# A change to a kernel

A Trainium2 kernel in raw Bass. Each change is traced through the code before it is run; then its result is given, and at the end why.

## The inputs

The reference program's inputs, by name, type and shape:

~~~text
x: float32 [4, 256, 256]
fside_BxS2xS2_0: float32 [4, 256, 256]
ctx_1024: float32 [4, 256, 128]
L0_attn_Wq: float32 [256, 256]
L0_attn_bq: float32 [256]
L0_attn_Wk: float32 [64, 256]
L0_attn_bk: float32 [64]
L0_attn_Wv: float32 [64, 256]
L0_attn_bv: float32 [64]
L0_attn_Wo: float32 [256, 256]
L0_attn_bo: float32 [256]
L0_attn_q_gain: float32 [16]
L0_ffn_w1: float32 [1024, 256]
L0_ffn_b1: float32 [1024]
L0_ffn_w2: float32 [256, 1024]
L0_ffn_b2: float32 [256]
L1_attn_Wq: float32 [256, 256]
L1_attn_Wkv_down: float32 [64, 256]
L1_attn_Wk_up: float32 [256, 64]
L1_attn_Wv_up: float32 [256, 64]
L1_attn_Wo: float32 [256, 256]
L1_xattn_Wq: float32 [128, 128]
L1_xattn_bq: float32 [128]
L1_xattn_Wk: float32 [128, 128]
L1_xattn_bk: float32 [128]
L1_ffn_gate_w: float32 [8, 256]
L1_ffn_w1: float32 [8, 352, 256]
L1_ffn_w2: float32 [8, 256, 176]
~~~

## The kernel

This version passes the check below. Parts that the changes do not touch are left out, as marked.

~~~python
import concourse.bass as bass
from concourse import mybir
from contextlib import ExitStack
def post_ln_decoder_two_layers(nc: bass.Bass, t: dict, out: bass.AP):
    F32 = mybir.dt.float32
    BF16 = mybir.dt.bfloat16
    F32R = mybir.dt.float32r
    I32 = mybir.dt.int32
    ALU = mybir.AluOpType
    ACT = mybir.ActivationFunctionType
    X = mybir.AxisListType.X
    P = 128
    B, S, D = t["x"].shape
    TT = B * S // P
    DC = D // P
    H, HD = 16, 16
    KV0 = t["L0_attn_Wk"].shape[0] // HD
# ... lines 18 to 23 left out
    VW = 2 * HD
    FF = t["L0_ffn_w1"].shape[0]
    FCH = FF // P
    LAT = t["L1_attn_Wkv_down"].shape[0]
    CX = t["ctx_1024"].shape[2]
# ... lines 29 to 36 left out
    MAGIC = 12582912.0
    RSQRT_SEED = 0x5F3759DF
    with ExitStack() as ctx:
# ... lines 40 to 43 left out
        PS = ctx.enter_context(nc.psum_tensor("PS", [P, 8, 512], F32))
        def bank(i, cols=512, off=0, rows=P):
            return PS[0:rows, i, off:off + cols]
        def bank16(i, cols=1024, off=0, rows=P):
# ... lines 48 to 50 left out
        xT = sb("xT", [P, DC, B * S])
        ident = sb("ident", [P, P])
        ident16 = sb("ident16", [P, P], BF16)
        ones = sb("ones", [P, P])
# ... lines 55 to 63 left out
        wqkvT = sb("wqkvT", [P, DC, D + 2 * KV0 * HD])
        woT = [sb("woT0", [P, DC, D]), sb("woT1", [P, DC, D])]
        bqkv = sb("bqkv", [P, D + 2 * KV0 * HD])
        bo = sb("bo", [P, D])
        gain = sb("gain", [P, H])
# ... lines 69 to 81 left out
        V1 = sb("V1", [P, TT, H, VW])
        PT = sb("PT", [P, 2, 3 * 512])
        on = sb("on", [P, 2, 2, D])
        OT = sb("OT", [P, 2, DC, S])
        qss = sb("qss", [P, 4 * (H + KV0)])
        qrs = sb("qrs", [P, 4 * (H + KV0)])
        qnt = sb("qnt", [P, 4 * (H + KV0)])
        mx = sb("mx", [P, 2, 2, H])
        mxr = sb("mxr", [P, 2, 2, H])
        mst = sb("mst", [P, 2, 2, 3, H], BF16)
        mT = sb("mT", [3 * H, 2, S], BF16)
# ... lines 93 to 112 left out
        def carve(off, shape, dt=F32):
# ... lines 114 to 134 left out
        def words_of(a, off, shape):
# ... lines 136 to 139 left out
            return a[:, off:off + n].rearrange(
                f"p ({' '.join(names)}) -> p {' '.join(names)}", **{names[i]: shape[i + 1] for i in range(len(shape) - 1)})
        V1_words = V1[:, :, :, :].rearrange("p a b c -> p (a b c)")
# ... lines 143 to 145 left out
        Kh = carve(8192, [P, B, H, S], BF16)
        qst = carve(16384, [P, 2, 2 * H * STK], BF16)
        kst = carve(19456, [P, 2, 2 * H * STK], BF16)
        Kh0 = carve(8192, [P, B, KV0, S], BF16)
        kst0 = carve(19456, [P, 2, 2 * KV0 * STK], BF16)
# ... lines 151 to 157 stand in the diff
        latT = xb[0:LAT, 0:4, :].rearrange("p a b -> p (a b)")
        f_nat = carve(10240, [P, B, 2, D])
        c_nat = carve(12288, [P, B, 2, CX])
        w1n = carve(13312, [P, FCH, D])
        w1t = carve(15360, [P, FCH, D], BF16)
# ... lines 163 to 209 left out
        w_loaded = {k: sem(f"{k}_loaded") for k in
                    ("ident", "const", "tables", "l0", "wo0", "f", "c", "w1", "w2", "l1", "xw", "gate", "m1", "m2")}
        qkv_bias_loaded = sem("qkv_bias_loaded")
        bias_loaded = sem("bias_loaded")
        ones_set = sem("ones_set")
# ... lines 215 to 235 left out
        xb_ready = sem("xb_ready")
        stored = sem("stored")
        abs_sum = sem("abs_sum")
        abs_tot = sem("abs_tot")
        thr_ready = sem("thr_ready")
# ... lines 241 to 248 stand in the diff
              "xw2", "nat2", "q32b", "q16b", "qtr2", "qT2", "wtr2", "wbc2")}
        Fs = {k: sem(f"f_{k}") for k in ("up", "gelu", "parts", "down")}
        Xs = {k: sem(f"x_{k}") for k in ("proj", "qk", "en", "mx", "exp", "norm", "tr", "attT")}
        Ms = {k: sem(f"m_{k}") for k in ("logit", "lg", "exp", "comb", "ctr", "GB", "gu", "sg", "um", "am", "high", "parts")}
        x_low = sem("x_low_part")
        x_low0 = sem("x_low_part_of_pair0")
        mw2_low = sem("mw2_low_part")
        G = []
        def group(srcs, dst, rows, cols, half, need):
            G.append((srcs, dst, rows, cols, half, need))
        for dc in range(DC):
            group([wq0n[:, r, dc * P:(dc + 1) * P] for r in range(3)], wqkvT[:, dc, :], P, 384, False, "l0")
        group([wo0n[:, r, dc * P:(dc + 1) * P] for dc in range(DC) for r in range(2)],
              woT[0][:, :, :].rearrange("p a b -> p (a b)"), P, 512, False, "wo0")
        NG0 = len(G)
# ... lines 264 to 284 left out
        NGM = len(G)
        for dc in range(DC):
            for gu in range(2):
                for c0 in range(0, EC, 4):
                    n = min(4, EC - c0)
                    group([m1n[:, gu, c, dc * P:(dc + 1) * P] for c in range(c0, c0 + n)],
                          [m[dc][:, gu, c0 * P:(c0 + n) * P] for m in (mw1H, mw1L)], P, n * P, False, "m1")
        NG2 = len(G)
        for c0 in range(0, EC, 2):
            n = min(2, EC - c0)
# ... lines 295 to 301 stand in the diff
            bank_ = k % 2 if k in BESIDE else 2 + k % 2 if k >= NG2 else k % 4
            eng_ = "act" if k >= NG2 else "dve" if k in BESIDE or k % 2 else "act"
            before = [j for j in range(k) if PLAN[j][0] == bank_]
            PLAN.append((bank_, eng_, 1 + sum(p[1] == eng_ for p in PLAN), before[-1] if before else None))
        def copied_out(eng, upto):
# ... lines 307 to 310 left out
        def pe_groups(pe, lo, hi):
            for k in range(lo, hi):
                srcs, dst, rows, cols, half, need = G[k]
                if need in ("t1", "t2"):
                    pe.wait_ge(tern_ready, int(need[1]))
                else:
                    pe.wait_ge(w_loaded[need], LOADS[need])
                bk, _, _, prev = PLAN[k]
# ... lines 319 to 326 left out
        def evac_groups(eng, copy, lo, hi, name):
            for k in range(lo, hi):
                srcs, dst, rows, cols, half, need = G[k]
                if PLAN[k][1] == name:
                    eng.wait_ge(wt_done, k + 1)
                    src = (bank16 if half else bank)(PLAN[k][0], cols, 0, rows)
                    if need == "m2":
                        copy(dst[0], src)
                        dst = dst[2]
                    copy(dst, src).then_inc(wt_act if name == "act" else wt_dve, 1)
# ... lines 337 to 358 left out
        def beside(L, step, g):
            lo, hi = (NG0, NGM) if L == 0 else (NGM, NG2)
# ... lines 361 to 372 left out
        def late_loads(sp):
            w = w_loaded
            sp.wait_ge(A[0]["stk_tr"], B * TG[0])
# ... lines 376 to 383 left out
        def expert_up_loads(sp, lo, hi):
            for e in range(lo, hi):
                for gu in range(2):
                    src = t["L1_ffn_w1"][e, gu * EI:(gu + 1) * EI, :].rearrange("(i c) d -> i c d", c=EC)
                    sp.dma_start(m1n[e * IB:(e + 1) * IB, gu, :, :], src).then_inc(w_loaded["m1"], 16)
        def expert_down_loads(sp):
            for r in range(2):
                sp.dma_start(m2n[:, r, :].rearrange("p (e i) -> p e i", e=E), t["L1_ffn_w2"][:, r * P:(r + 1) * P, :].rearrange("e h i -> h e i")).then_inc(w_loaded["m2"], 16)
        def mrow_dmas(sp, L, b):
            sp.wait_ge(A[L]["mT"], b + 1)
            for k in range(3):
                sp.dma_start(Qh[MROW + k:MROW + k + 1, b, :, :],
                             mT[k * H:(k + 1) * H, b % 2, :]).then_inc(A[L]["mrow"], 16)
# ... lines 397 to 399 left out
        K_SLOTS = {"hi": (1, 6, 2), "mid": (2, 5, 2), "lo": (0, 1, 1)}
        def stack_buffer(L, slot, which):
            buf = qst if which == "q" else (kst0 if L == 0 else kst)
            return buf[:, slot % 2, :]
        def stack(L, u, which, part):
            nh = H if which == "q" else KVH[L]
            if L == 0:
                rows = stack_buffer(0, u, which)[:, 0:2 * nh * STK]
                nh = 2 * nh
            else:
                rows = stack_buffer(1, u // 2, which)[:, (u % 2) * nh * STK:(u % 2 + 1) * nh * STK]
# ... lines 411 to 419 stand in the diff
        def remainder(L, u, which):
            nh = (2 * H if which == "q" else 2 * KVH[0]) if L == 0 else H
            o = 0 if which == "q" else 2 * H * HD
            return rem[:, u % 2, o:o + nh * HD].rearrange("p (h d) -> p h d", d=HD)
        def stack_views(L, u, part):
            res_ = []
            for which in "qk":
                dst = stack(L, u, which, part)
                src = remainder(L, u, which)
                n = dst.shape[2]
                res_.append((src.unsqueeze(2).to_broadcast([P, dst.shape[1], n, HD]), dst))
            return res_
        def tr_groups(L, b):
            gs = []
            for which, nh, dst in (("k", KVH[L], Kh0 if L == 0 else Kh), ("q", H, Qh)):
                buf = stack_buffer(L, b, which)[:, 0:2 * nh * STK].rearrange("p (t h s) -> p t h s", t=2, h=nh)
                for g in range(nh // HG):
                    srcs = [buf[:, half, h, :] for h in range(HG * g, HG * g + HG) for half in range(2)]
                    gs.append((srcs, dst[0:STK, b, HG * g:HG * g + HG, :].rearrange("p a b -> p (a b)")))
            return gs
# ... lines 440 to 446 stand in the diff
        bias_b1 = sem("b1_loaded")
        y_ready = sem("y_ready")
        def quant_transposes(pe, b):
            pe.wait_ge(Q["q16"], b + 1)
# ... lines 451 to 468 left out
        def _(sp):
            w = w_loaded
            xv = t["x"].rearrange("b (h p) d -> p (b h) d", p=P)
            sp.dma_start(ident[:, :], t["ident"]).then_inc(w["ident"], 16)
# ... lines 473 to 478 left out
            sp.dma_start(masks[:, :, :], t["masks"].bitcast(BF16)).then_inc(w["tables"], 16)
            sp.dma_start(order[:, :], t["order"]).then_inc(w["tables"], 16)
            sp.dma_start(bo[:, :], t["L0_attn_bo"].partition_broadcast(P)).then_inc(bias_loaded, 16)
            sp.dma_start(b2[:, :], t["L0_ffn_b2"].partition_broadcast(P)).then_inc(bias_loaded, 16)
            sp.dma_start(xbias[:, 0:1], t["L1_xattn_bq"].unsqueeze(1)).then_inc(bias_loaded, 16)
            sp.dma_start(xbias[:, 1:2], t["L1_xattn_bk"].unsqueeze(1)).then_inc(bias_loaded, 16)
# ... lines 485 to 489 left out
            sp.wait_ge(A[1]["stk_tr"], B * TG[1])
            sp.wait_ge(A[1]["lo"], TT)
# ... lines 492 to 504 left out
        def _(pool):
            w = w_loaded
            count = {}
            def alone(ins, signal=p_step):
                count[signal.name] = count.get(signal.name, 0) + 1
                ins.then_inc(signal, 1)
# ... lines 511 to 544 left out
            for n in range(B * NG):
                pool.wait_ge(A[0]["pT"], 3 * n + 2)
# ... lines 547 to 549 left out
                pool.wait_ge(A[0]["pT"], 3 * n + 3)
# ... lines 551 to 565 left out
            for b in range(B):
                for k in range(2):
                    ins = pool.tensor_scalar(xP[:, b, k, :], xP[:, b, k, :], xsm[:, b, k:k + 1], None, ALU.mult)
                ins.then_inc(Xs["norm"], 1)
# ... lines 570 to 593 left out
            inverse_deviations(5, 0)
            inverse_deviations(5, 2)
        @block.scalar
        def _(act):
            w = w_loaded
# ... lines 599 to 605 stand in the diff
                return nc.scalar.activation(dst, src, ACT.Copy)
            def evac_xT(stage, lo=0, hi=B):
                for b in range(lo, hi):
                    act.wait_ge(xtr_done, turned(stage, b))
                    if stage in xH:
                        copy(xH[stage][:, :, b * S:(b + 1) * S], bank(xT_bank(stage, b)).rearrange("p (c s) -> p c s", c=DC))
                    copy(xT[:, :, b * S:(b + 1) * S], bank(xT_bank(stage, b)).rearrange("p (c s) -> p c s", c=DC))\
# ... lines 613 to 619 left out
                                         accum_out=tsum[:, k:k + 1]).then_inc(abs_sum, 1)
            def attn_front(L):
                a = A[L]
                def latents(n):
                    act.wait_ge(a["lat"], n + 1)
# ... lines 625 to 649 stand in the diff
                        hi_part(L, u)
                    if b > 0:
                        evac_stacks(L, b - 1)
                    for u in (2 * b, 2 * b + 1):
                        mid_part(L, u)
# ... lines 655 to 657 left out
                evac_stacks(L, B - 1)
            def evac_stacks(L, b):
                a = A[L]
                for g in range(TG[L]):
                    n = b * TG[L] + g
                    if stack_evac(L, n)[0] == "act":
                        act.wait_ge(a["stk_tr"], n + 1)
                        copy(tr_groups(L, b)[g][1], bank16(4 + n % 4, 1024, 0, STK)).then_inc(a["ev_act"], 1)
            def mid_part(L, u):
                a = A[L]
                act.wait_ge(a["rem"], u + 1)
                for src, dst in stack_views(L, u, "mid"):
                    last = copy(dst, src)
                last.then_inc(a["mid"], 1)
            def hi_part(L, u):
                a = A[L]
                act.wait_ge(a["sq"], u + 1) if L == 0 else act.wait_ge(a["proj"], u + 1)
                b = u if L == 0 else u // 2
                if b >= 2:
                    act.wait_ge(a["stk_tr"], (b - 1) * TG[L])
                for which in "qk":
                    dst = stack(L, u, which, "hi")
                    src = part_source(L, u, which)
                    if L == 0:
                        nh = H if which == "q" else KVH[0]
                        for half in range(2):
                            last = copy(dst[:, half * nh:(half + 1) * nh],
                                        src[:, half].unsqueeze(2).to_broadcast([P, nh, 3, HD]))
                    else:
                        last = copy(dst, src.unsqueeze(2).to_broadcast([P, H, 3, HD]))
                last.then_inc(a["hi"], 1)
            def copy_outputs(L, j):
                a = A[L]
                act.wait_ge(a["av"], j + 1)
                if j >= 2:
                    act.wait_ge(a["ot2"], j - 1)
                copy(OS[:, j % 2, :], bank(output_bank(j), S)).then_inc(a["os"], 1)
            def copy_OT(L, b):
                a = A[L]
                act.wait_ge(a["otr"], b + 1)
                copy(OT[:, b % 2, :, :].rearrange("p a b -> p (a b)"), bank(7)).then_inc(a["OT"], 1)
            def exponentials(L, n, j):
                a = A[L]
                act.wait_ge(a["sT"], 3 * n + j + 1)
                if n >= 2 and j == 0:
                    act.wait_ge(a["av"], n - 1)
                nc.scalar.activation(PT[:, n % 2, 512 * j:512 * (j + 1)], bank(3 + j), ACT.Exp, scale=NEG_SCALE)\
                    .then_inc(a["pT"], 1)
            def attn_back(L):
                a = A[L]
                for step in range(STEPS):
                    for g in range(NG):
# ... lines 710 to 716 left out
                        if g == 0 and 1 <= step <= B:
                            act.wait_ge(a["mtr"], step)
                            if step >= 3:
                                act.wait_ge(a["mrow"], 48 * (step - 2))
                            copy(mT[:, (step - 1) % 2, :], bank16(7, S, 0, 3 * H)).then_inc(a["mT"], 1)
# ... lines 722 to 733 left out
            for n in range(2):
                for k in range(2):
                    act.wait_ge(bias_loaded, 16 * 4)
                    act.wait_ge(Xs["proj"], 2 * n + k + 1)
                    nc.scalar.activation(xqk[:, k, n * 512:(n + 1) * 512], bank(4 + k), ACT.Identity,
                                         bias=xbias[:, k:k + 1]).then_inc(Xs["qk"], 1)
            evac_xT(1, 2, 4)
            for b in range(B):
                act.wait_ge(Xs["mx"], b + 1)
# ... lines 743 to 746 left out
            act.wait_ge(ones_set, 2)
            def integers(b):
# ... lines 749 to 752 left out
                for i in range(4):
                    ins = nc.scalar.activation(q32[:, b % 2, i, :], PS[:, k + i // 2, (i % 2) * D:(i % 2 + 1) * D], ACT.Identity,
                                               bias=roundup[:, 0:1], scale=rrq[:, b, i:i + 1])
                ins.then_inc(Q["q32"], 1)
            def copy_qT(b):
                act.wait_ge(Q["qtr"], b + 1)
                copy(qT[:, b].rearrange("p a b c -> p (a b c)"), bank16(4 + b % 2)).then_inc(Q["qT"], 1)
            def copy_row_scales(b):
# ... lines 761 to 763 left out
                copy(wbc[:, b % 2, :], bank(b % 2, D)).then_inc(Q["wbc"], 1)
# ... lines 765 to 785 left out
            for b in range(B):
                act.wait_ge(Q["atr"], b + 1)
                copy(aT[:, b, :], bank(2 + b % 2, S)).then_inc(Q["aT"], 1)
# ... lines 789 to 839 left out
            def high_part(n):
# ... lines 841 to 843 left out
                copy(amP[:, n % 3, 0, :], am[:, n % 2, :]).then_inc(Ms["high"], 1)
# ... lines 845 to 859 left out
        def _(dve):
            v = nc.vector
            steps = [0]
            def link(ins):
                steps[0] += 1
                ins.then_inc(v_step, 1)
                dve.wait_ge(v_step, steps[0])
# ... lines 867 to 881 left out
            def tile_stats(stage, b):
# ... lines 883 to 887 left out
                for i in range(2):
                    ins = v.bn_stats(stat[:, 2 * (b % 2) + i, :], r[:, b % 2, i, :])
                if b % 2:
                    link(ins)
            def norm_stats(stage, b):
# ... lines 893 to 895 left out
                for i in range(4):
                    ins = v.bn_aggr(mv[:, i, :], stat[:, i, :])
                ins.then_inc(variances, 1)
            def norm_apply(stage, b):
                r = sums_of(stage, b)
                dve.wait_ge(rstd_ready, normed(stage, b) // 2 + 1)
                for i in range(4):
                    ins = v.tensor_scalar(x[:, 2 * b + i, :], r[:, i // 2, i % 2, :], mv[:, i, 0:1], rstd[:, i:i + 1],
                                          ALU.subtract, ALU.mult)
                    if i % 2:
                        ins.then_inc(x_normed, 1)
# ... lines 907 to 909 left out
            def rem_part(L, u):
                a = A[L]
                if u >= 2:
                    dve.wait_ge(a["lo"], u - 1)
                dve.wait_ge(a["hi"], u + 1)
                for which in "qk":
                    hi = stack(L, u, which, "hi")[:, :, 0, :]
                    src = part_source(L, u, which)
                    dst = remainder(L, u, which)
                    if L == 0:
                        nh = H if which == "q" else KVH[0]
                        for half in range(2):
                            ins = v.tensor_tensor(dst[:, half * nh:(half + 1) * nh], src[:, half],
                                                  hi[:, half * nh:(half + 1) * nh], ALU.subtract)
                    else:
                        ins = v.tensor_tensor(dst, src, hi, ALU.subtract)
                ins.then_inc(a["rem"], 1)
            def lo_part(L, u):
                a = A[L]
                dve.wait_ge(a["mid"], u + 1)
                for which in "qk":
                    mid = stack(L, u, which, "mid")[:, :, 0, :]
                    ins = v.tensor_tensor(stack(L, u, which, "lo")[:, :, 0, :], remainder(L, u, which), mid, ALU.subtract)
                ins.then_inc(a["lo"], 1)
            def evac_stacks(L, b):
                a = A[L]
                for g in range(TG[L]):
                    n = b * TG[L] + g
                    if stack_evac(L, n)[0] == "dve":
                        dve.wait_ge(a["stk_tr"], n + 1)
                        v.tensor_copy(tr_groups(L, b)[g][1], bank16(4 + n % 4, 1024, 0, STK)).then_inc(a["ev_dve"], 1)
            def thresholds():
                for k in range(2):
                    dve.wait_ge(abs_tot, 1)
                    link(v.tensor_scalar(tthr[:, k, 0:1], bank(0, 1, k), 1.0 / (FF * D), 1e-8, ALU.mult, ALU.max))
                    link(v.tensor_scalar(tthr[:, k, 0:1], tthr[:, k, 0:1], 0.5, None, ALU.mult))
                    v.tensor_scalar(tthr[:, k, 1:2], tthr[:, k, 0:1], -1.0, None, ALU.mult).then_inc(thr_ready, 1)
            def ternary(k):
                wn, wt = ((w1n, w1t), (w2n, w2t))[k]
# ... lines 949 to 1016 stand in the diff
                            rem_part(L, u)
                            v.tensor_copy(V1[:, u, :, 0:HD],
                                          bank(2 * (u % 2) + 1, D).rearrange("p (h d) -> p h d", d=HD))\
                                .then_inc(a["v_ready"], 1)
                        if b >= 1:
                            evac_stacks(L, b - 1)
                        for u in (2 * b, 2 * b + 1):
                            lo_part(L, u)
                    evac_stacks(L, B - 1)
            def row_maxima(L, b, g, m, between):
                a = A[L]
                set_ = score_set(m)
                dve.wait_ge(a["smax"], 2 * m + 1)
                v.tensor_reduce(mx[:, b % 2, 0, HG * g:HG * g + HG],
                                bank(set_).rearrange("p (h s) -> p h s", h=HG), X, ALU.max).then_inc(a["mx"], 1)
                if between is not None:
                    divide_outputs(L, between)
                dve.wait_ge(a["smax"], 2 * m + 2)
                v.tensor_reduce(mx[:, b % 2, 1, HG * g:HG * g + HG],
                                PS[:, set_ + 1:set_ + 3, :].rearrange("p a (h s) -> p (a h) s", h=2), X, ALU.max)\
                    .then_inc(a["mx"], 1)
            def divide_outputs(L, j):
                a = A[L]
                b, g = j // NG, j % NG
                dve.wait_ge(a["ot2"], j + 1)
# ... lines 1042 to 1045 left out
                v.tensor_tensor(on[:, b % 2, :, HG * HD * g:HG * HD * (g + 1)]
                                .rearrange("p t (h d) -> p t h d", h=HG), o[:, :, :, 0:HD],
                                rsum[:, j % 2].unsqueeze(3).to_broadcast([P, 2, HG, HD]),
                                ALU.mult).then_inc(a["on"], 1)
            def channel_maxima(b):
                dve.wait_ge(xT_ready, turned(1, b))
                ins = v.tensor_reduce(amx[:, 0, b * DC:(b + 1) * DC], xT[:, :, b * S:(b + 1) * S], X, ALU.max,
# ... lines 1053 to 1075 left out
            def attn_back(L):
                a = A[L]
                for step in range(STEPS):
                    for g in range(NG):
                        n = (step - LAG) * NG + g
                        if step < B:
                            row_maxima(L, step, g, step * NG + g, n - 1 if n >= 1 else None)
                            if g == NG - 1:
                                k = step % 2
                                if step >= 2:
                                    dve.wait_ge(a["mtr"], step - 1)
                                dve.wait_ge(a["mx"], 2 * NG * (step + 1))
# ... lines 1088 to 1090 left out
                                v.tensor_tensor(mst[:, k, :, 2, :], mxr[:, k], mst[:, k, :, 1, :], ALU.subtract)\
                                    .then_inc(a["mst"], 1)
# ... lines 1093 to 1124 left out
            dve.wait_ge(ones_set, 3)
            attn_front(0)
            attn_back(0)
            for b in range(B):
                dve.wait_ge(Xs["en"], b + 1)
                v.tensor_reduce(xmx[:, b, :], bank(b).rearrange("p (t s) -> p t s", t=2), X, ALU.max,
                                negate=True).then_inc(Xs["mx"], 1)
            def smooth_scales(linear, n):
                link(v.tensor_scalar(amx[:, :, 0:n], amx[:, :, 0:n], Q_EPS, None, ALU.max))
                link(v.reciprocal(qs[:, 0, 0:n], amx[:, 1, 0:n]))
                v.tensor_tensor(qs[:, 0, 0:n], amx[:, 0, 0:n], qs[:, 0, 0:n], ALU.mult).then_inc(ratio_ready, 1)
                dve.wait_ge(root_ready, linear)
                link(v.reciprocal(qs[:, 0, 0:n], qs[:, 1, 0:n]))
            def row_scales(b, nat, ready=v_step):
                link(v.tensor_reduce(rsc[:, b, :], nat, X, ALU.max, apply_absolute_value=True))
                link(v.tensor_scalar(rsc[:, b, :], rsc[:, b, :], Q_EPS, 1.0 / 127.0, ALU.max, ALU.mult))
                ins = v.reciprocal(rrq[:, b, :], rsc[:, b, :])
                if ready is v_step:
                    link(ins)
                else:
                    ins.then_inc(ready, 1)
            def whole_numbers(b):
# ... lines 1147 to 1149 left out
                v.tensor_scalar(q16[:, b % 2], q32[:, b % 2], -MAGIC, None, ALU.add).then_inc(Q["q16"], 1)
# ... lines 1151 to 1153 left out
            for b in range(B):
                for c in range(DC):
                    j = b * DC + c
                    v.tensor_scalar(xw[:, b, 0, c, :], xT[:, c, b * S:(b + 1) * S], qs[:, 0, j:j + 1], None, ALU.mult)
                    ins = v.tensor_scalar(xw[:, b, 1, c, :], fT[:, b, c, :], qs[:, 1, j:j + 1], None, ALU.mult)
# ... lines 1159 to 1171 left out
            for b in range(B):
# ... lines 1173 to 1176 left out
                for i in range(2):
                    ins = v.scalar_tensor_tensor(hh[:, b % 2, i, :], bank(6 + b % 2, D, i * D), rsc[:, b, i:i + 1],
# ... lines 1179 to 1186 left out
            def round2(b):
# ... lines 1188 to 1192 left out
                for i in range(4):
                    ins = v.tensor_scalar(q32[:, b % 2, i, 0:CX], nat[:, i, :], rrq[:, b, i:i + 1], MAGIC, ALU.mult, ALU.add)
                ins.then_inc(Q["q32b"], 1)
            def quantised_residual(b):
                dve.wait_ge(y_ready, 4 * 1 + b + 1)
                dve.wait_ge(Q["wbc2"], b + 1)
                for i in range(2):
                    ins = v.scalar_tensor_tensor(y2[:, b % 2, i, :], bank(6 + b if b < 2 else b, D, i * D), rsc[:, b, i:i + 1],
# ... lines 1201 to 1213 left out
            for n in range(2 * FCH + 1):
# ... lines 1215 to 1230 left out
                if n in (FCH + 1, 2 * FCH):
                    b0 = 0 if n == FCH + 1 else 2
# ... lines 1233 to 1239 left out
            def router(pair, parts=(0, 1, 2)):
# ... lines 1241 to 1268 left out
                if 2 in parts:
# ... lines 1270 to 1274 left out
                    v.tensor_copy(combw[:, tl].rearrange("p t e i -> p (t e) i"),
                                  flat(gq_).unsqueeze(2).to_broadcast([P, 4 * E, IB])).then_inc(Ms["comb"], 1)
# ... lines 1277 to 1279 left out
            def gated(n):
# ... lines 1281 to 1285 left out
                v.tensor_tensor(um[:, n % 2, :], bank(2 * (n % 2) + 1), GB[:, blk * 512:(blk + 1) * 512],
                                ALU.mult).then_inc(Ms["um"], 1)
                dve.wait_ge(Ms["um"], n + 1)
                dve.wait_ge(Ms["sg"], n + 1)
                v.tensor_tensor(am[:, n % 2, :], sgm[:, n % 2, :], um[:, n % 2, :], ALU.mult).then_inc(Ms["am"], 1)
# ... lines 1291 to 1333 left out
        def _(pe):
            mm = nc.tensor.matmul
            def transpose_x(stage, lo=0, hi=B):
                for b in range(lo, hi):
# ... lines 1338 to 1355 left out
                    for c in range(DC):
                        for k in range(2):
                            last = nc.tensor.transpose(bank(xT_bank(stage, b), P, c * S + k * P),
                                                       x[:, 2 * b + k, c * P:(c + 1) * P], ident[:, :])
                    last.then_inc(xtr_done, 1)
            def context(b):
                pe.wait_ge(xT_ready, turned(4, b))
                if b >= 2:
                    pe.wait_ge(xT_ready, turned(4, 3))
                bk = b if b < 2 else 4 + b
                for k in range(2):
                    for c in range(DC):
# ... lines 1368 to 1373 stand in the diff
                    pe.wait_ge(xT_ready, turned(3, 2 * n + 1))
                    pe.wait_ge(out_read, 12 if n else 10)
                    for c in range(DC):
                        last = mm(bank(latent_bank(n), 512, 0, LAT), wdT[:, c, :], xT[:, c, n * 512:(n + 1) * 512],
                                  start=(c == 0), stop=(c == DC - 1))
                    last.then_inc(a["lat"], 1)
                if L == 1:
                    latents(0)
                def project_tile(tt):
# ... lines 1383 to 1393 stand in the diff
                        if tt >= 2:
                            pe.wait_ge(a["v_ready"], tt - 1)
                        for c in range(DC):
                            mm(bank(2 * k, D), xT[:, c, ts], wqT1[:, c, :], start=(c == 0), stop=(c == DC - 1))
                        mm(bank(2 * k, D, D), latT[:, ts], wupT[:, 0:D], start=True, stop=True)
                        last = mm(bank(2 * k + 1, D), latT[:, ts], wupT[:, D:2 * D], start=True, stop=True)
                    last.then_inc(a["proj"], 1)
# ... lines 1401 to 1409 stand in the diff
                        pe.wait_ge(abs_sum, k + 1)
                        last = mm(bank(0, 1, k), ones[:, :], tsum[:, k:k + 1], start=True, stop=True)
                    last.then_inc(abs_tot, 1)
                    stack_transposes(0, 2)
                    stack_transposes(0, 3)
# ... lines 1415 to 1426 left out
            def stack_transposes(L, b, lo=0, hi=None):
                a = A[L]
                pe.wait_ge(a["lo"], b + 1 if L == 0 else 2 * b + 2)
                for g, (srcs, dst) in list(enumerate(tr_groups(L, b)))[lo:hi]:
# ... lines 1431 to 1433 left out
                    elif n == 1 and L == 1:
                        pe.wait_ge(a["lat_ready"], 2)
                    if n >= 4:
                        who, count = stack_evac(L, n - 4)
                        pe.wait_ge(a["ev_" + who], count)
                    for i, s_ in enumerate(srcs):
                        last = nc.tensor.transpose(bank16(4 + n % 4, P, i * P, STK), s_, ident16[:, :])
                    last.then_inc(a["stk_tr"], 1)
            def attn_back(L):
# ... lines 1443 to 1448 left out
                for n in range(last_n - 3, last_n + 1):
                    who, count = stack_evac(L, n)
                    pe.wait_ge(a["ev_" + who], count)
# ... lines 1452 to 1459 left out
                def max_scores(b, g, m, between):
                    set_ = score_set(m)
                    if m >= 2 * NG:
                        pe.wait_ge(a["mx"], 2 * m - 1)
                    elif m >= 2:
                        pe.wait_ge(a["mx"], 2 * (m - 1))
# ... lines 1466 to 1472 left out
                    last.then_inc(a["smax"], 1)
                    if between is not None:
                        output_rows(between)
                    if m >= 2 * NG:
                        pe.wait_ge(a["mx"], 2 * m)
                    for j in range(2):
                        bk = set_ + 1 + j
# ... lines 1480 to 1488 left out
                    last.then_inc(a["smax"], 1)
                def exp_scores(b, g, n):
                    R = STK + 3
                    if n == 0:
                        pe.wait_ge(a["mx"], 2 * (LAG * NG - 1))
                    for j in range(2):
                        bk = 3 + j
                        if n >= 1:
                            pe.wait_ge(a["pT"], 3 * (n - 1) + j + 1)
# ... lines 1498 to 1503 left out
                        last.then_inc(a["sT"], 1)
                    if n >= 1:
                        pe.wait_ge(a["pT"], 3 * n)
# ... lines 1507 to 1512 left out
                    last.then_inc(a["sT"], 1)
                def values(j):
                    b, g = j // NG, j % NG
                    pe.wait_ge(a["pT"], 3 * (j + 1))
                    if causal:
                        pe.wait_ge(kept, 2 * (j + 1))
                    if j > LAG * NG:
                        pe.wait_ge(a["on"], j - 1)
                    elif j == LAG * NG:
                        pe.wait_ge(a["mx"], 2 * B * NG)
                    elif j >= 1:
                        pe.wait_ge(a["on"], j)
# ... lines 1525 to 1533 left out
                    last.then_inc(a["av"], 1)
                def output_rows(j):
                    pe.wait_ge(a["os"], j + 1)
                    for k in range(2):
                        last = nc.tensor.transpose(bank(output_bank(j), P, S + k * P), OS[:, j % 2, k * P:(k + 1) * P], ident[:, :])
                    last.then_inc(a["ot2"], 1)
                def transpose_maxima(b):
                    pe.wait_ge(a["mst"], b + 1)
                    if b >= LAG + 1:
                        pe.wait_ge(out_read, 12 * L + b - LAG)
                    elif b >= 1:
                        pe.wait_ge(a["mT"], b)
# ... lines 1546 to 1548 left out
                    last.then_inc(a["mtr"], 1)
                def transpose_outputs(b):
                    pe.wait_ge(a["on"], NG * (b + 1))
                    if b + LAG + 1 <= B:
                        pe.wait_ge(a["mT"], b + LAG + 1)
# ... lines 1554 to 1566 left out
                for step in range(STEPS):
                    for g in range(NG):
                        n = (step - LAG) * NG + g
                        if n >= 0:
                            if g == 0:
                                pe.wait_ge(a["mrow"], 48 * (step - LAG + 1))
# ... lines 1573 to 1577 left out
                        lo, hi = beside(L, step, g)
                        if hi > lo and step == B and g == 0:
                            pe.wait_ge(a["mx"], 2 * B * NG)
# ... lines 1581 to 1595 left out
                output_rows(B * NG - 1)
                if L == 1:
                    context(1)
                transpose_outputs(B - 1)
                if L == 0:
# ... lines 1601 to 1611 stand in the diff
            copied_out(pe, NG0 + 3)
            for n in range(2):
                for k in range(2):
                    if n >= 1:
                        pe.wait_ge(Xs["qk"], 2 * n + k - 1)
                    mm(bank(4 + k), xwT[:, k, :], ctxT[:, 2 * n:2 * n + 2, :].rearrange("p a b -> p (a b)"),
                       start=True, stop=True).then_inc(Xs["proj"], 1)
            pe.wait_ge(Xs["qk"], 4)
# ... lines 1620 to 1753 left out
            def logits(pair):
                pe.wait_ge(xT_ready, turned(5, 2 * pair + 1))
                for i in range(4):
                    tt = 4 * pair + i
# ... lines 1758 to 1868 left out
~~~

## The check

Each version is built for the chip and then run in the instruction-level simulator with its race detector on. The run must end, and the outputs must be finite and agree with the reference within bounds. A version can fail by a data race, a semaphore race, a deadlock, NaN or inf, wrong values, a read of memory that it has not written, or a refusal by the build. The simulator fills memory that was never written with NaN and refuses most reads of bytes that still belong to an earlier tile.

## Change 1, to the kernel above

~~~diff
--- before.py
+++ after.py
@@ -151,7 +151,8 @@
         res4 = [words_of(xb_words, 0, [P, 2, 2, D]), words_of(V1_words, 3072, [P, 2, 2, D])]
         rem = carve(22528, [P, 2, 2 * 2 * H * HD])
         att_words = attT[:, :, :, :].rearrange("p a b c -> p (a b c)")
-        qk = att_words[:, 0:1280].rearrange("p (a b c) -> p a b c", a=2, b=2)
+        qro2 = att_words[:, 0:1280].rearrange("p (a b c) -> p a b c", a=2, b=2)
+        turned_part = att_words[:, 1280:1920].rearrange("p (t n) -> p t n", t=2)
         HEADS0 = H + KV0
         qsq = PT[:, 0, 0:4 * HEADS0 * HD].rearrange("p (a t n) -> p a t n", a=2, t=2)
         qro = PT[:, 1, 0:4 * HEADS0 * HD].rearrange("p (a t n) -> p a t n", a=2, t=2)
@@ -241,8 +242,8 @@
         low_ready = sem("low_ready")
         tern_ready = sem("tern_ready")
         A = [{k: sem(f"l{L}_{k}") for k in
-              ("proj", "proj_read", "lat", "lat_ready", "v_ready", "hi", "rem", "mid", "lo", "squared", "stk_tr",
-               "sq", "ev_act", "ev_dve", "smax", "mx", "mst", "mtr", "mT", "mrow", "sT", "pT", "av", "os", "ot2", "on",
+              (("proj_read", "squared", "summed", "sq"), ("lat", "lat_ready"))[L] +
+              ("proj", "v_ready", "hi", "rem", "mid", "lo", "stk_tr", "ev_act", "ev_dve", "smax", "mx", "mst", "mtr", "mT", "mrow", "sT", "pT", "av", "os", "ot2", "on",
                "otr", "OT")} for L in range(2)]
         Q = {k: sem(f"q_{k}") for k in
              ("xw", "nat", "q32", "q16", "qtr", "qT", "h", "wtr", "wbc", "hh", "sg", "aa", "atr", "aT",
@@ -295,7 +296,7 @@
             group([m2n[:, r, c::EC] for c in range(c0, c0 + n) for r in range(2)],
                   [m[:, c0:c0 + n, :].rearrange("p a b -> p (a b)") for m in (mw2H, mw2L, mw2f)], P, n * 256, False, "m2")
         LOADS = {"l0": 16 * 3, "wo0": 16, "f": 16, "c": 16, "w1": 16, "w2": 16, "l1": 16 * 5, "xw": 32, "gate": 16,
-                 "m1": 16 * 16, "m2": 32, "const": 16 * 2, "tables": 16 * 2, "ident": 16}
+                 "m1": 16 * 16, "m2": 32, "const": 16 * 3, "tables": 16 * 2, "ident": 16}
         BESIDE = range(NG0, NG2)
         PLAN = []
         for k in range(len(G)):
@@ -411,9 +412,13 @@
             buf = rows.rearrange("p (h s d) -> p h s d", h=nh, s=PIECES)
             lo, hi, st = (Q_SLOTS if which == "q" else K_SLOTS)[part]
             return buf[:, :, lo:hi:st, :]
+        def rotated(b):
+            return (qro, qro2)[b // 2][:, b % 2]
+        def projection(tt, cols, off=0):
+            return bank((4, 5, 2, 3, 0, 1, 2, 3)[tt], cols, off)
         def part_source(L, u, which):
             if L == 0:
-                a = qro[:, u % 2, :, 0:D] if which == "q" else qro[:, u % 2, :, D:D + KV0 * HD]
+                a = rotated(u)[:, :, 0:D] if which == "q" else rotated(u)[:, :, D:D + KV0 * HD]
                 return a.rearrange("p t (h d) -> p t h d", d=HD)
             o = 0 if which == "q" else D
             return bank(2 * (u % 2), D, o).rearrange("p (h d) -> p h d", d=HD)
@@ -440,7 +445,7 @@
         TG = [KVH[L] // HG + NG for L in range(2)]
         def stack_evac(L, n):
             if L == 0:
-                who = ["dve" if k >= 2 * TG[0] and k % 2 else "act" for k in range(n + 1)]
+                who = ["dve" if k >= TG[0] and k % 2 else "act" for k in range(n + 1)]
             else:
                 who = ["dve" if k % 4 else "act" for k in range(n + 1)]
             return who[-1], who.count(who[-1])
@@ -599,7 +604,7 @@
             act.dma_start(bqkv[:, 0:D], t["L0_attn_bq"].partition_broadcast(P)).then_inc(qkv_bias_loaded, 16)
             act.dma_start(bqkv[:, D:D + 64], t["L0_attn_bk"].partition_broadcast(P)).then_inc(qkv_bias_loaded, 16)
             act.dma_start(bqkv[:, D + 64:D + 128], t["L0_attn_bv"].partition_broadcast(P)).then_inc(qkv_bias_loaded, 16)
-            act.dma_start(gain[:, :], t["L0_attn_q_gain"].partition_broadcast(P)).then_inc(qkv_bias_loaded, 16)
+            act.dma_start(gain[:, :], t["L0_attn_q_gain"].partition_broadcast(P)).then_inc(w["const"], 16)
             act.dma_start(rope[:, :, :, :], t["rope"]).then_inc(w["const"], 16)
             act.dma_start(ident16[:, :], t["ident16"].bitcast(BF16)).then_inc(w["const"], 16)
             def copy(dst, src):
@@ -625,25 +630,39 @@
                     copy(latT[:, n * 512:(n + 1) * 512], bank(latent_bank(n), 512, 0, LAT)).then_inc(a["lat_ready"], 1)
                 if L == 1:
                     latents(0)
-                def squares(b):
-                    act.wait_ge(a["proj_read"], 2 * b + 2)
-                    nc.scalar.activation(qsq[:, b % 2], qk[:, b % 2], ACT.Square).then_inc(a["squared"], 1)
+                def values_and_squares(tt):
+                    if tt < 4:
+                        act.wait_ge(a["proj_read"], tt + 1)
+                    else:
+                        act.wait_ge(a["proj"], tt + 1)
+                    if tt == 4:
+                        act.wait_ge(a["summed"], 1)
+                    copy(V1[:, tt, 0:KV0, 0:HD], projection(tt, 64, D + 64).rearrange("p (h d) -> p h d", d=HD))\
+                        .then_inc(a["v_ready"], 1)
+                    nc.scalar.activation(qsq[:, tt // 2 % 2, tt % 2, :], projection(tt, D + 64), ACT.Square)\
+                        .then_inc(a["squared"], 1)
                 if L == 0:
-                    squares(0)
-                    squares(1)
+                    act.wait_ge(ones_set, 3)
+                    for tt in range(4):
+                        values_and_squares(tt)
                     abs_sums()
-                    for b in (0, 2):
-                        hi_part(L, b)
-                        hi_part(L, b + 1)
-                        mid_part(L, b)
-                        mid_part(L, b + 1)
-                        if b == 0:
-                            squares(2)
-                            squares(3)
-                        evac_stacks(L, b)
-                        evac_stacks(L, b + 1)
-                        if b == 0:
-                            evac_groups(act, copy, NG0 - 1, NG0, "act")
+                    values_and_squares(4)
+                    values_and_squares(5)
+                    hi_part(L, 0)
+                    values_and_squares(6)
+                    values_and_squares(7)
+                    hi_part(L, 1)
+                    mid_part(L, 0)
+                    mid_part(L, 1)
+                    evac_stacks(L, 0)
+                    hi_part(L, 2)
+                    evac_stacks(L, 1)
+                    evac_groups(act, copy, NG0 - 1, NG0, "act")
+                    hi_part(L, 3)
+                    mid_part(L, 2)
+                    mid_part(L, 3)
+                    evac_stacks(L, 2)
+                    evac_stacks(L, 3)
                     return
                 for b in range(B):
                     for u in (2 * b, 2 * b + 1):
@@ -949,68 +968,66 @@
                 dve.wait_ge(low_ready, 2 * k + 2)
                 v.scalar_tensor_tensor(wt.rearrange("p a b -> p (a b)"), wn.rearrange("p a b -> p (a b)"),
                                        tthr[:, k, 0:1], tmpw, ALU.is_gt, ALU.subtract).then_inc(tern_ready, 1)
-            def read_projections(b):
+            def root_mean_squares(b0):
                 a = A[0]
-                for k in range(2):
-                    tt = 2 * b + k
-                    bk = tt % 4
-                    dve.wait_ge(a["proj"], tt + 1)
-                    v.tensor_tensor(V1[:, tt, 0:KV0, 0:HD],
-                                    bank(bk, 64, D + 64).rearrange("p (h d) -> p h d", d=HD),
-                                    bqkv[:, D + 64:D + 128].rearrange("p (h d) -> p h d", d=HD),
-                                    ALU.add).then_inc(a["v_ready"], 1)
-                    v.tensor_tensor(qk[:, b % 2, k, :], bank(bk, D + 64), bqkv[:, 0:D + 64], ALU.add)\
-                        .then_inc(a["proj_read"], 1)
-            def normed_queries_and_keys(b0):
-                a = A[0]
-                dve.wait_ge(a["squared"], b0 + 2)
-                q2 = qk[:, :, :, :].rearrange("p a t n -> p (a t n)")
+                dve.wait_ge(a["squared"], 2 * b0 + 4)
                 sq = qsq.rearrange("p a t n -> p (a t n)")
-                link(v.tensor_reduce(qss[:, :], sq.rearrange("p (h d) -> p h d", d=HD), X, ALU.add))
+                v.tensor_reduce(qss[:, :], sq.rearrange("p (h d) -> p h d", d=HD), X, ALU.add).then_inc(a["summed"], 1)
+                dve.wait_ge(a["summed"], b0 // 2 + 1)
                 link(v.tensor_scalar(qss[:, :], qss[:, :], 1.0 / HD, RMS_EPS, ALU.mult, ALU.add))
                 rsqrt(qrs[:, :], qss[:, :], qnt[:, :])
                 rq = qrs[:, :].rearrange("p (t h) -> p t h", t=4)[:, :, 0:H]
                 link(v.tensor_tensor(rq, rq, gain[:, :].unsqueeze(1).to_broadcast([P, 4, H]), ALU.mult))
-                q3 = q2.rearrange("p (h d) -> p h d", d=HD)
-                link(v.tensor_tensor(q3, q3, qrs[:, :].unsqueeze(2).to_broadcast([P, 4 * HEADS0, HD]), ALU.mult))
+            def normed_queries_and_keys(b):
+                n = 2 * HEADS0
+                scale = qrs[:, (b % 2) * n:(b % 2 + 1) * n]
+                q3 = rotated(b).rearrange("p t (h d) -> p (t h) d", d=HD)
+                v.tensor_tensor(q3, q3, scale.unsqueeze(2).to_broadcast([P, n, HD]), ALU.mult).then_inc(A[0]["sq"], 1)
             def rotate(b):
                 a = A[0]
-                if b >= 2:
-                    dve.wait_ge(a["lo"], b - 1)
                 hf = HD // 2
                 for k in range(2):
-                    qi, ri, si = (z[:, b % 2, k, :].rearrange("p (h d) -> p h d", d=HD) for z in (qk, qro, qsq))
+                    if b < 2:
+                        dve.wait_ge(a["proj"], 2 * b + k + 1)
+                    else:
+                        dve.wait_ge(a["squared"], 2 * b + k + 1)
+                    qi, ri, si = (z.rearrange("p (h d) -> p h d", d=HD)
+                                  for z in (projection(2 * b + k, D + 64), rotated(b)[:, k, :], turned_part[:, k, :]))
                     cos = rope[:, k, 0, :].unsqueeze(1).to_broadcast([P, HEADS0, HD])
                     s1 = rope[:, k, 1, 0:hf].unsqueeze(1).to_broadcast([P, HEADS0, hf])
                     s2 = rope[:, k, 1, hf:HD].unsqueeze(1).to_broadcast([P, HEADS0, hf])
                     v.tensor_tensor(ri, qi, cos, ALU.mult)
                     v.tensor_tensor(si[:, :, 0:hf], qi[:, :, hf:HD], s1, ALU.mult)
-                    ins = v.tensor_tensor(si[:, :, hf:HD], qi[:, :, 0:hf], s2, ALU.mult)
-                link(ins)
-                ro, sq = (z[:, b % 2].rearrange("p t n -> p (t n)") for z in (qro, qsq))
-                v.tensor_tensor(ro, ro, sq, ALU.add).then_inc(a["sq"], 1)
+                    v.tensor_tensor(si[:, :, hf:HD], qi[:, :, 0:hf], s2, ALU.mult).then_inc(a["proj_read"], 1)
+                dve.wait_ge(a["proj_read"], 2 * b + 2)
+                ro = rotated(b)
+                link(v.tensor_tensor(ro, ro, turned_part, ALU.add))
             def attn_front(L):
                 a = A[L]
                 if L == 0:
-                    dve.wait_ge(qkv_bias_loaded, 16 * 4)
                     dve.wait_ge(w_loaded["const"], LOADS["const"])
-                    read_projections(0)
-                    read_projections(1)
-                    for b in (0, 2):
-                        normed_queries_and_keys(b)
-                        rotate(b)
-                        rotate(b + 1)
-                        rem_part(0, b)
-                        rem_part(0, b + 1)
-                        if b == 0:
-                            read_projections(2)
-                            read_projections(3)
-                        else:
-                            thresholds()
-                        lo_part(0, b)
-                        lo_part(0, b + 1)
-                        evac_stacks(0, b)
-                        evac_stacks(0, b + 1)
+                    rotate(0)
+                    rotate(1)
+                    root_mean_squares(0)
+                    normed_queries_and_keys(0)
+                    normed_queries_and_keys(1)
+                    rotate(2)
+                    rem_part(0, 0)
+                    rotate(3)
+                    rem_part(0, 1)
+                    lo_part(0, 0)
+                    lo_part(0, 1)
+                    root_mean_squares(2)
+                    normed_queries_and_keys(2)
+                    normed_queries_and_keys(3)
+                    evac_stacks(0, 1)
+                    rem_part(0, 2)
+                    rem_part(0, 3)
+                    thresholds()
+                    lo_part(0, 2)
+                    lo_part(0, 3)
+                    evac_stacks(0, 2)
+                    evac_stacks(0, 3)
                 else:
                     for b in range(B):
                         for u in (2 * b, 2 * b + 1):
@@ -1368,6 +1385,11 @@
                         last = mm(bank(bk, S, k * S), xT[:, c, b * S + k * P:b * S + (k + 1) * P], attT[:, b, c, :],
                                   start=(c == 0), stop=(c == DC - 1))
                 last.then_inc(context_ready, 1)
+            def add_bias(tt):
+                if tt >= 6:
+                    pe.wait_ge(A[0]["proj_read"], tt - 3)
+                    pe.wait_ge(A[0]["squared"], tt - 3)
+                mm(projection(tt, 384), ones[0:1, :], bqkv[0:1, :], start=True, stop=False)
             def project(L):
                 a = A[L]
                 def latents(n):
@@ -1383,11 +1405,11 @@
                     b = tt // 2
                     ts = slice(tt * P, (tt + 1) * P)
                     if L == 0:
+                        if tt >= 2:
+                            add_bias(tt)
                         pe.wait_ge(xT_ready, b + 1)
-                        if tt >= 4:
-                            pe.wait_ge(a["proj_read"], tt - 3)
                         for c in range(DC):
-                            last = mm(bank(tt % 4, 384), xT[:, c, ts], wqkvT[:, c, :], start=(c == 0), stop=(c == DC - 1))
+                            last = mm(projection(tt, 384), xT[:, c, ts], wqkvT[:, c, :], start=False, stop=(c == DC - 1))
                     else:
                         k = tt % 2
                         pe.wait_ge(a["lat_ready"], b // 2 + 1)
@@ -1401,9 +1423,12 @@
                 if L == 0:
                     for tt in range(TT):
                         project_tile(tt)
+                    pe.wait_ge(w_loaded["const"], LOADS["const"])
+                    pe.wait_ge(w_loaded["tables"], LOADS["tables"])
                     stack_transposes(0, 0)
                     stack_transposes(0, 1)
                     pe.wait_ge(a["proj_read"], 2 * B)
+                    pe.wait_ge(a["squared"], 2 * B)
                     pe_groups(pe, NG0 - 1, NG0)
                     pe.wait_ge(ones_set, 1)
                     for k in range(2):
@@ -1601,11 +1626,13 @@
                     transpose_x(1, 0, 2)
                 project_outputs(B - 1)
             pe.wait_ge(w_loaded["ident"], LOADS["ident"])
+            pe.wait_ge(ones_set, 1)
+            pe.wait_ge(qkv_bias_loaded, 16 * 3)
+            add_bias(0)
+            add_bias(1)
             pe_groups(pe, 0, NG0 - 1)
             transpose_x(0)
             copied_out(pe, NG0 - 1)
-            pe.wait_ge(w_loaded["const"], LOADS["const"])
-            pe.wait_ge(w_loaded["tables"], LOADS["tables"])
             project(0)
             copied_out(pe, NG0)
             attn_back(0)
~~~

### Trace

1. The hunks in order.
- Carves: `qk` becomes `qro2` (attT words 0:1280), and `turned_part` is added at words 1280:1920.
- Semaphores: four names exist only in A[0], `summed` is new, and `lat`/`lat_ready` exist only in A[1].
- `LOADS["const"]` goes from 32 to 48.
- `rotated` and `projection` are added. Projection banks are 4,5,2,3,0,1,2,3.
- `stack_evac(0)`: odd k from TG[0] on goes to DVE.
- The gain DMA now signals `const`.
- ACT: `values_and_squares`, and a new order of hi/mid/evac.
- DVE: rotation comes first and scaling after, also in a new order.
- PE: `add_bias` is added, tile matmuls use `start=False`, the const/tables waits move later, and a `squared` wait precedes the last group.

2. Sizes. D=256 and KV0=4, so D+64=320, HEADS0=20 and qrs has 80 columns. `qsq` takes 4*20*16=1280 words of 1536. `turned_part` is 2*320=640 words, ending at 1920. `OT`-like shapes give attT 4*2*256=2048 words, though its declaration is left out. `scale` is `qrs[:, 0:40]` or `[:, 40:80]`, matching (t h)=40. `rotated(b)` is [P,2,320] with contiguous t and n, so the merge works.

3. DMA counts. `qkv_bias_loaded` gets bq, bk and bv, 48 in all, and PE waits `16 * 3`. `const` gets gain, rope and ident16, 48. Both waits need the full total, so no partial completion satisfies them. DVE waits const before reading rope or gain.

4. Bias operands. `ones[0:1, :]` is [1,128] and `bqkv[0:1, :]` is [1,384], so K=1, the output is 128x384 and both operands are in SBUF. `ones_set` 1 and the bias wait precede `add_bias(0)`. The bias matmul starts the group, and the c matmuls use `start=False` and add. That is right only if nothing else on PE clears the bits of that bank meanwhile.

5. What runs between `add_bias(0/1)` (banks 4, 5) and tile 0? Groups 0 and 1 use `k % 4`, banks 0 and 1. `transpose_x(0)` uses `xT_bank(0, b)`, whose definition is left out. Banks 4 or 5 there would wipe the bias. The printed lines neither show nor contradict a safe mapping such as 2,3,6,7. With that mapping `add_bias(2)` on bank 2 follows tile 0's `xT_ready` 1, and `add_bias(3)` follows tile 2's `xT_ready` 2. This stays a residual risk.

6. Bank reuse. Tiles 4 and 5 take banks 0 and 1 after `copied_out(pe, NG0 - 1)`. Tile 6 takes bank 2, where `add_bias` waits `proj_read` 3 and `squared` 3: tile 2 has been read by DVE and ACT. Tile 7 waits 4 and 4. Group 2 (bank 2) and the abs sums (bank 0) follow both counts at 8. The ACT value copy comes ahead of the square on a strict FIFO queue, so `squared` covers it.

7. Can ACT and DVE touch one bank together? For tt<4, DVE goes first and ACT waits `proj_read` tt+1. For tt>=4, ACT goes first on `proj` and DVE waits `squared` 2b+k+1, i.e. 5,6,7,8. Each pair is serialized, which the PSUM page of the Trainium skill requires even of two readers.

8. `qsq` reuse: tile 4 writes slot [0,0] after `summed` 1, and the reduction raises that after reading all four slots. Tiles 5 to 7 follow on the same ACT queue. The second reduction waits `squared` 8.

9. Rotation. In `rotate(0)` each k writes `ri`, then both halves of `si`, and the last raises `proj_read`. The wait for 2b+2 precedes the add, and `link` finishes the add before `rotate(1)` rewrites `turned_part`. The add completes before `normed_queries_and_keys` too. One scale per head commutes with a rotation inside the head, and squares of the unrotated biased values are what the old code summed. The gain is applied to columns 0:H of each t. The values agree.

10. The removed wait `lo` b-1 protected `qro` against `rotate(2)`. Now b=2,3 write `qro2`, so tiles 0 and 1 stay intact for `hi_part` and `rem_part`. Is `qrs` overwritten early by `root_mean_squares(2)`? `normed(1)` was issued before the linked add of `rotate(2)` on the FIFO vector queue, and that link's wait passed.

11. V1: ACT now writes it after `ones_set` 3, the wait DVE used. `v_ready` still reaches 8.

12. Progress, first trips. DVE rotates 0 and 1 (`proj_read` 4). ACT squares 0..3 (`squared` 4). DVE raises `summed` 1, then `sq` 1 and 2. ACT does 4 and 5 (`squared` 6), then hi 0 on `sq` 1, then 6 and 7 (`squared` 8), then hi 1. DVE: rotate 2, rem 0 on hi 1, rotate 3, rem 1 on hi 2. ACT mid 0 and 1 follow rem 1 and 2, and DVE lo 0 and 1 follow mid. No cycle.

13. Middle trip. TG[0]=1+4=5, taking HG=4. n=0..4 all belong to ACT, so the missing DVE `evac_stacks(0, 0)` loses nothing. For b=1 DVE takes 5,7,9 and ACT takes 6,8. ACT `hi_part(2)` needs `sq` 3 and `stk_tr` 5. DVE raises `sq` 3 before its own evacuation. PE's n=9 needs `ev_dve` 1 from n=5, and DVE waits only `stk_tr` 6 for that. Tile n=0 goes to bank 4 after `lo` 1, behind both readers of projection 0.

14. Last trips. ACT evacuates group 2, whose PE side waits `proj_read` and `squared` 8, both already reachable. Then hi 3 waits `sq` 4 and `stk_tr` 10. DVE rem 2 needs hi 3 counts and rem 3 needs 4. `thresholds` needs `abs_tot`, which PE raises after group 2, from ACT sums made earlier. mid 2 and 3, lo 2 and 3, and `stack_transposes(0, 2)` on `lo` 3 follow. ACT and DVE evacuate both remaining blocks, and the ev counts come from the same `stack_evac` list.

15. ident16: its first use shown is in `stack_transposes`, behind the relocated const wait. Layer 1 paths shown use none of the removed names, and layer 0 does not call latents.

16. Weighing. No printed line yields a race, a cycle or a changed value. The riskiest access is the early bias in banks 4 and 5, held over `transpose_x(0)`. Groups 0 and 1 close their part with `k % 4`, while the transpose banks are unseen. The other new risk, projection bank reuse, is closed by the two waits in `add_bias`. The forecast is that it passes.

Verdict before the run: it passes the check (chance of passing: 77 in 100).

### Result

The version passed the check. It also gave the right result on a Trainium2 chip.

## Why change 1 passed

A near version failed with a data race:

~~~text
PsumBankConflict: PSUM bank conflict (core 0): Activation READ(PS) and the earlier DVE READ(PS) both use PSUM bank 4, partitions 0-31, and nothing orders them: the earlier instruction is DVE instruction #4 and engine Activation is only synchronized with DVE instructions through #1.
Prior Instruction I-1321 : DVE TensorTensor out=[dt.float32@attT_set+1288:[[2048, 128], [16, 20], [1, 8]]] in=[dt.float32@PS_set+2048:[[4096, 128], [16, 20], [1, 8]], dt.float32@rope_set+24:[[64, 128], [0, 20], [1, 8]]] op=AluOpType.mult  update:S[l0_proj_read]++1
[cut]
~~~

From that version to this one:

~~~diff
--- before.py
+++ after.py
@@ -632,5 +632,8 @@
                     latents(0)
                 def values_and_squares(tt):
-                    act.wait_ge(a["proj"], tt + 1)
+                    if tt < 4:
+                        act.wait_ge(a["proj_read"], tt + 1)
+                    else:
+                        act.wait_ge(a["proj"], tt + 1)
                     if tt == 4:
                         act.wait_ge(a["summed"], 1)
@@ -985,5 +988,8 @@
                 hf = HD // 2
                 for k in range(2):
-                    dve.wait_ge(a["proj"], 2 * b + k + 1)
+                    if b < 2:
+                        dve.wait_ge(a["proj"], 2 * b + k + 1)
+                    else:
+                        dve.wait_ge(a["squared"], 2 * b + k + 1)
                     qi, ri, si = (z.rearrange("p (h d) -> p h d", d=HD)
                                   for z in (projection(2 * b + k, D + 64), rotated(b)[:, k, :], turned_part[:, k, :]))
~~~

The easiest place to break is a projection bank, which now has two reading engines. ACT's `values_and_squares` copies the value columns and squares the rest. DVE's `rotate` reads the same bank through `projection(2 * b + k, D + 64)`. The Trainium skill's PSUM page says that two engines on one bank and quadrant collide, reads against reads included, and the message applies the same rule.

In the near version both engines waited for `proj`, and neither waited for the other's read of the same tile. The message names the pair in bank 4, the bank of tile 0: DVE's multiply into `attT_set+1288`, the second half of each head in `turned_part` for k=0, which updates `l0_proj_read`, against an Activation read. Nothing ordered them.

Here the wait goes one way for each tile. For tt < 4, ACT waits `a["proj_read"], tt + 1`, raised by DVE's last read of that tile. For tiles 4 to 7, DVE waits `a["squared"], 2 * b + k + 1`, that is 5 to 8, raised by ACT's last read. The message shows only the tile 0 conflict; one on the later tiles was likely, and was not reported. The direction swap makes no cycle: `summed` 1 needs only squares 1 to 4, and ACT's tiles 4 and 5 then need `summed` and `proj`. Reuse of banks 2 and 3 is held by the two waits in `add_bias`.

The trace in hindsight. The forecast was right, and step 7 decided it: it pairs the two readers for both halves of the tiles, and the near version's message confirms for tile 0 that this order is needed. Steps 6 and 12 support it. Step 5 rested on left-out lines: `xT_bank(0, b)` is not printed and the mapping 2,3,6,7 was a guess. The pass, with the right result on the chip, settles that the early bias in banks 4 and 5 survives `transpose_x(0)`, but not which mapping is used. Step 14 relied on the left-out body of `abs_sums`; the run ended, so no cycle lies there.

To carry over. When a second engine starts to read a PSUM bank and quadrant, check for each tile that one reader is ordered after the other's last read, since a shared wait on the producer does not order two readers. If the direction changes between tiles, run the counts to rule out a cycle.
